# A change to a kernel

A Trainium2 kernel in raw Bass. Each change is traced through the code before it is run; then its result is given, and at the end why.

## The inputs

From the reference program:

~~~python
kernel_name = 'mk_seq_preln_d1_jaxref_r4_7b0c52'
~~~

The reference program's inputs, by name, type and shape:

~~~text
L0_attn_x: float32 [2, 2048, 256]
L0_attn_Wq: float32 [256, 256]
L0_attn_Wk: float32 [256, 256]
L0_attn_Wv: float32 [256, 256]
L0_attn_Wb: float32 [256, 4]
L0_attn_conv_q: float32 [256, 1, 4]
L0_attn_conv_k: float32 [256, 1, 4]
L0_attn_conv_v: float32 [256, 1, 4]
L0_attn_g: float32 [64]
L0_attn_Wo: float32 [256, 256]
L0_ffn_centroids: float32 [8, 256]
L0_ffn_routing_bias: float32 [8]
L0_ffn_Wfc_r: float32 [8, 1024, 256]
L0_ffn_Wproj_r: float32 [8, 256, 1024]
L0_ffn_Wfc_sh: float32 [2, 1024, 256]
L0_ffn_Wproj_sh: float32 [2, 256, 1024]
~~~

## The kernel

This version passes the check below. Parts that the changes do not touch are left out, as marked.

~~~python
from contextlib import ExitStack
import numpy as np
import concourse.bass as bass
from concourse import mybir
ALU = mybir.AluOpType
ACT = mybir.ActivationFunctionType
F32 = mybir.dt.float32
F16 = mybir.dt.float16
I32 = mybir.dt.int32
AX_X = mybir.AxisListType.X
P = 128
BATCH, SEQ, D = 2, 2048, 256
TOK = BATCH * SEQ
NH, HD = 4, 64
CH = 64
TAPS = 4
EPS = 1e-5
DB = D // P
GRP = 512
GT = GRP // P
GROUPS = TOK // GRP
ROUNDS = GROUPS // BATCH
GCH = GRP // CH
LEVELS = 6
FF = 1024
FB = FF // P
N_SH, N_RT, TOPK = 2, 8, 2
SLOTS = N_SH + N_RT
PIECE = 1024
PIECES = 2 * DB * FF // PIECE
SH_PIECES = N_SH * PIECES
RT_PIECES = N_RT * PIECES
# ... lines 33 to 36 left out
PROJ_ORDER = (2, 3, 6, 7, 4, 5, 0, 1)
CONV_ORDER = (2, 3, 4, 5, 0, 1)
XT = 256
SLOTS_A = 16
XB = XT // P
X_TILES = TOK // XT
TTOK = TOK // P
FULL_TILES = TOK * TOPK // XT
PAIR_TILES = N_RT * P // XT
R_TILES = FULL_TILES + PAIR_TILES
IDX_COLS = R_TILES * XB
X_SCALE = 256.0
W_SCALE = 256.0
# ... lines 50 to 52 left out
FED = 7
# ... lines 54 to 57 left out
G_EARLY, G_ROUTED = FED, FED + EARLY
G_FINAL = G_ROUTED + R_TILES
U_EARLY, U_ROUTED = N_SH * FED, N_SH * (FED + EARLY)
# ... lines 61 to 78 stand in the diff
class Ring:
    def __init__(self, banks, fills, sem_full, sem_empty):
        self.banks, self.fills = banks, fills
        self.at = {name: i for i, (name, _) in enumerate(fills)}
        self.sem_full, self.sem_empty = sem_full, sem_empty
        self.count = {e: sum(o == e for _, o in fills) for e in sem_empty}
        self.rank = [sum(o == e for _, o in fills[:i]) for i, (_, e) in enumerate(fills)]
    def bank(self, name):
        return self.banks[self.at[name] % len(self.banks)]
    def full(self, n, name):
        return self.sem_full, n * len(self.fills) + self.at[name] + 1
    def empty(self, n, name):
        i = self.at[name]
        e = self.fills[i][1]
        return self.sem_empty[e], n * self.count[e] + self.rank[i] + 1
    def free(self, n, name):
        i = self.at[name]
        if i >= len(self.banks):
            return self.empty(n, self.fills[i - len(self.banks)][0])
        last = [k for k in range(len(self.fills)) if k % len(self.banks) == i % len(self.banks)][-1]
# ... lines 99 to 108 stand in the diff
BACK_FILLS = (
    [("Y1", "act"), ("Z1", "dve")]
    + [(f"{w}{s - (w == 'XT')}", "dve" if w == "Z" else "act") for s in range(2, LEVELS) for w in ("Y", "XT", "Z")]
)
TAIL_FILLS = (
# ... lines 114 to 120 left out
AHEAD_FILLS = [(f"xnT{d}", "dve") for d in range(DB)]
DOWN_SLOTS = {1: (0, 0), 3: (0, 1), 5: (1, 0), 6: (1, 1)}
UP_SLOT = SLOTS_A - 4 * N_SH
class Tile:
    def __init__(self, g, rows=None, k=None, half=None):
        self.g, self.rows, self.k, self.half = g, rows, k, half
# ... lines 127 to 136 left out
    def turn(self):
# ... lines 138 to 156 left out
def early_tile(v):
    return Tile(G_EARLY + v, REST_ROWS[v])
# ... lines 159 to 165 left out
def late_units(eng, turn, up, down, between=None, spare=None, looped=L_TILES):
    units = [(early_tile(v), e) for v in range(EARLY) for e in range(N_SH)]
    units += [(routed_tile(i), 0) for i in range(L_TILES)]
    base = N_SH * EARLY
    def step(k):
        if k + 1 < len(units):
            up(*units[k + 1])
        if k + 2 < len(units) and units[k + 2][1] == 0:
            turn(units[k + 2][0])
        down(*units[k])
        if spare and k + 1 < len(LOADS):
            spare(k + 1)
        if between:
            between(k)
    turn(units[0][0])
    up(*units[0])
    if spare:
        spare(0)
    for k in range(base + PEELED):
        step(k)
    pairs = (looped - 2 - PEELED) // 2
    with eng.Fori(PEELED // 2, PEELED // 2 + pairs) as k:
        for j in range(2):
            up(looped_tile(k, j + 1), 0)
            turn(looped_tile(k, j + 2))
            down(looped_tile(k, j), 0)
    for k in range(base + PEELED + 2 * pairs, len(units)):
        step(k)
# ... lines 194 to 197 left out
for _v in range(FINAL):
    COMBOS += [("acc", PER_FINAL * _v + q) for q in range(PER_FINAL)]
    COMBOS += [("own", _v, c) for c in range(XB)]
# ... lines 201 to 211 stand in the diff
                extra(slot, t)
SPLIT_AT = [(8, 1), (9, 1), (13, 1), (14, 1), (8, 2), (9, 2), (13, 2), (14, 2)]
def build(nc, x, w_proj, conv_w, g_col, w_o, cent, bias, w_ffn,
          ident, lvl_masks, eye2, head_sel, head_ones, block_tri, row_iota, tile_iota, pref, lane_iota, col_iota, tok_base, part_iota, out):
    ctx = ExitStack()
    with ctx:
        def sb(name, shape, dt=F32):
# ... lines 219 to 224 left out
        ys_d = nc.dram_tensor("ys_d", (R_TILES * XT, D), F32).ap()
        W = sb("W", [P, SLOTS * PIECES, 2, PIECE], F16)
        arena = W[:, N_SH * PIECES:, :, :].rearrange("p a b c -> p (a b c)").bitcast(F32)
        late_room = sb("late_room", [P, 8192])
        arena_used = [0]
        def early(*shape):
            n = int(np.prod(shape))
            assert arena_used[0] + n <= N_RT * PIECES * PIECE, (arena_used, n)
            a = arena[:, arena_used[0]:arena_used[0] + n]
            arena_used[0] += n
            if len(shape) == 1:
                return a
            names = "abcd"[:len(shape)]
            return a.rearrange(f"p ({' '.join(names)}) -> p {' '.join(names)}",
                               **{k: s for k, s in zip(names[1:], shape[1:])})
        idt = sb("idt", [P, P])
        wstage = sb("wstage", [P, 2, PIECE])
        logits = sb("logits", [P, TTOK, N_RT])
        def carve(room, start, shape, dt=F32):
            n = int(np.prod(shape)) // (2 if dt == F16 else 1)
            a = room[:, start:start + n]
            a = a.bitcast(dt) if dt != F32 else a
            if len(shape) > 1:
                names = "abcd"[:len(shape)]
                a = a.rearrange(f"p ({' '.join(names)}) -> p {' '.join(names)}",
                                **{k: z for k, z in zip(names[1:], shape[1:])})
            return a, start + n
        late = 0
        xg, bt, yo, xs, hs = [], [], [], [], []
        for tiles, shape, dt in ((xg, (XB, D), F32), (bt, (XB, D), F32), (yo, (XB, D), F32),
                                 (xs, (2, DB, XT), F16), (hs, (2, FB, XT), F16)):
            for _ in range(2):
                tile, late = carve(late_room[:], late, shape, dt)
                tiles.append(tile)
# ... lines 259 to 279 stand in the diff
        eid = sb("eid", [P, XB * L_TILES], I32)
        pos_i = sb("pos_i", [P, 2, TTOK], I32)
        lane = sb("lane", [P, 2, TTOK], I32)
        col = sb("col", [P, 2, TTOK], I32)
# ... lines 284 to 286 left out
        at = 0
        acc, yrow = [], []
        for _ in range(ACCS):
            tile, at = carve(arena, at, (D,))
            acc.append(tile)
        for _ in range(YROWS):
            tile, at = carve(arena, at, (TOPK, D))
# ... lines 294 to 296 left out
        xnT = early(DB * GRP).bitcast(F16).rearrange("p (a d t) -> p a d t", a=2, d=DB)
        kr_room = early(GT * D)
        Kr = kr_room.rearrange("p (d t) -> p d t", d=DB)
        xn = kr_room.rearrange("p (k d) -> p k d", k=GT)
        KbT = early(DB, GRP)
        sqK = KbT
# ... lines 303 to 311 stand in the diff
            rooms.append(early(*shape))
        wo = early(DB, D)
        cen = early(DB, N_RT)
# ... lines 315 to 322 left out
        xl, _ = carve(late_room[:], 0, (GT, D))
# ... lines 324 to 348 left out
        rstd2 = early(GT)
        nmr2 = early(GT)
# ... lines 351 to 356 stand in the diff
        wo_scaled = sem("wo_scaled")
        xl_in = [sem(f"xl_in{b}") for b in range(BATCH)]
# ... lines 359 to 362 left out
        xn_ready = sem("xn_ready")
# ... lines 364 to 367 left out
        xnT_high = sem("xnT_high")
# ... lines 369 to 380 left out
        rnorm = sem("rnorm")
# ... lines 382 to 407 left out
        route_in = sem("route_in")
# ... lines 409 to 421 left out
        rw_high = sem("rw_high")
        rw_low = sem("rw_low")
        scored = sem("scored")
        route = sem("route")
        mask_ready = sem("mask_ready")
        ranked = sem("ranked")
        picked = sem("picked")
        tops_ready = sem("tops_ready")
        routed = sem("routed")
        lanes_hot = sem("lanes_hot")
        cols_hot = sem("cols_hot")
        cols_tagged = sem("cols_tagged")
        table_done = sem("table_done")
        idx_ready = sem("idx_ready")
# ... lines 436 to 443 left out
        fr = Ring([ps[:, b, :] for b in (0, 1)], FRONT_FILLS, sem("front_full"),
                  {"act": sem("front_act"), "dve": sem("front_dve")})
        bk = Ring([ps[:, b, :] for b in (2, 3)], BACK_FILLS, sem("back_full"),
                  {"act": sem("back_act"), "dve": sem("back_dve")})
        tl = Ring([ps[:, b, :] for b in (4, 7)], TAIL_FILLS, sem("tail_full"),
                  {"act": sem("tail_act"), "dve": sem("tail_dve")})
        ah = Ring([ps[:, 7, :]], AHEAD_FILLS, sem("ahead_full"), {"dve": sem("ahead_dve")})
# ... lines 451 to 482 left out
        def _(sp):
# ... lines 484 to 513 left out
            def load_tile(t):
                if t.turn >= 2:
                    sp.wait_ge(x_turned, t.turn - 1)
                sp.dma_start(xg[t.par], rows_of(x2n_d, t.rows)).then_inc(x_loaded[t.par], 16)
# ... lines 518 to 520 left out
            def load_piece(p):
                if p >= 2:
                    sp.wait_ge(rw_low, p - 1)
                else:
                    sp.wait_ge(w_split, SH_PIECES)
                src = w_ffn[SH_PIECES + p:SH_PIECES + p + 1].rearrange("a p n -> p (a n)")
                sp.dma_start(wstage[:, p % 2, :], src).then_inc(rw_in[p % 2], 16)
            PIECES_AT = {(6, 0): range(0, 4), (6, 1): range(4, 7), (6, 2): range(7, 8), (6, 3): range(8, 9),
                         (7, 0): range(9, 12), (7, 1): range(12, 15), (7, 2): range(15, 16)}
            for n in range(GROUPS):
                b = n % BATCH
# ... lines 532 to 537 stand in the diff
                    load_piece(p)
                if 0 <= n - 2 < FED:
# ... lines 540 to 542 left out
                sp.wait_ge(x2n_ready, GT * (n + 1))
                sp.dma_start(tokens(x2n_d, n), x2n).then_inc(tokens_out[b], 16)
# ... lines 545 to 548 left out
                sp.wait_ge(base_ready, n + 1)
                sp.dma_start(tokens(base_d, n), xr).then_inc(tokens_out[b], 16)
                for p in PIECES_AT.get((n, 3), ()):
# ... lines 552 to 566 stand in the diff
            load_base(early_tile(1))
            def load_before(k):
                for p in range(EP + 2 + sum(LOADS[:k + 1]), min(EP + 2 + sum(LOADS[:k + 2]), RT_PIECES)):
# ... lines 570 to 580 left out
            def store_routed(t):
                sp.wait_ge(y_out, t.unit() + 1)
                dst = ys_d[bass.ds(t.i * XT, XT), :].rearrange("(k p) d -> p k d", p=P)
# ... lines 584 to 622 left out
        def _(pool):
# ... lines 624 to 664 left out
            def ahead(slot, n, b):
# ... lines 666 to 673 left out
            def gather_static(i):
                t = routed_tile(i)
                pool.wait_ge(x_turned, t.turn - 1)
                for c in range(XB):
                    gather(t, c, idx[:, XB * i + c:XB * i + c + 1])
            def gather_looped(k, j):
                t = looped_tile(k, j)
                pool.wait_ge(x_turned, t.turn - 1)
                pool.tensor_copy(gath[:, j, :], idx[:, bass.ds(t.i * XB, XB)]).then_inc(gath_copied, 1)
                settled(pool, gath_copied, t.i - (PEELED - 1))
# ... lines 684 to 693 stand in the diff
                gather_static(i)
            pairs = (R_TILES - 2 - PEELED) // 2
# ... lines 696 to 700 left out
            def load_final(q):
                t = routed_tile(R_TILES + q)
                pool.wait_ge(x_turned, t.turn - 1)
# ... lines 704 to 724 left out
        def _(act):
# ... lines 726 to 732 left out
            def front(slot, n, b):
                def silu(m):
                    i = CONV_ORDER.index(m)
                    act.wait_ge(conv_step, 3 * DB * (TAPS - 1) * n + (TAPS - 1) * (i + 1))
                    at = conv_at(m, b)
                    act.activation(at, at, ACT.Silu).then_inc(silu_done, 1)
                    if m in (2, 3):
                        act.wait_ge(silu_done, 3 * DB * n + i + 1)
                        act.activation(sqK[:, m - DB], at, ACT.Square).then_inc(squares, 1)
                def project(m):
                    act.wait_ge(*fr.full(n, f"proj{m}"))
                    act.activation(pre[:, m, TAPS - 1:], fr.bank(f"proj{m}"), ACT.Copy,
                                   scale=1.0 / (X_SCALE * W_SCALE)).then_inc(pre_ready, 1)
                    act.activation(conv_at(m, b), fr.bank(f"proj{m}"), ACT.Copy,
                                   scale=cw_down[:, m:m + 1]).then_inc(fr.empty(n, f"proj{m}")[0], 1)
                def gate(d):
                    act.wait_ge(*fr.full(n, f"proj{3 * DB + d}"))
                    act.activation(th[b][:, d], fr.bank(f"proj{3 * DB + d}"), ACT.Tanh,
                                   scale=0.5 / (X_SCALE * W_SCALE)).then_inc(fr.empty(n, f"proj{3 * DB + d}")[0], 1)
# ... lines 752 to 757 left out
                if slot == 1:
                    if n >= 2:
                        act.wait_ge(*tl.empty(n - 2, f"ZK{DB - 1}"))
                    gate(0)
                if slot == 2:
# ... lines 763 to 776 stand in the diff
                    project(0)
                    silu(4)
                if slot == 6:
                    project(1)
# ... lines 781 to 803 left out
            def back(slot, n, b):
# ... lines 805 to 809 left out
            def tail(slot, n, b):
# ... lines 811 to 822 left out
                if slot == 11:
# ... lines 824 to 827 left out
                    for k in range(GT):
                        act.activation(x2n[:, k], xr[:, k], ACT.Identity, bias=nmr2[:, k:k + 1],
                                       scale=rstd2[:, k:k + 1]).then_inc(x2n_ready, 1)
                if slot == 13:
                    for d in range(DB):
                        put(tl, n, f"x2nT{d}", x2nT[:, d])
                if slot == 14 and n < FED:
                    act.wait_ge(*tl.empty(n, f"x2nT{DB - 1}"))
                    if n >= 2:
# ... lines 837 to 843 stand in the diff
                        act.wait_ge(*ah.full(n - 1, "xnT1"))
# ... lines 845 to 854 stand in the diff
                               scale=1.0 / (X_SCALE * W_SCALE)).then_inc(gelu_done, 1)
            def high(n, b, c):
                act.wait_ge(gelu_done, 4 * n + c + 1)
                act.activation(hs[b][:, 0, 2 * c:2 * c + 2].rearrange("p f t -> p (f t)"), up_bank(n, c),
                               ACT.Copy, scale=H_SCALE).then_inc(h_high, 1)
            def up_piece(slot, n, b):
# ... lines 861 to 867 left out
            def split_piece(slot, t):
                for p in range(SH_PIECES):
                    if (slot, t) == SPLIT_AT[p]:
                        act.wait_ge(w_in[p % 2], 16 * (p // 2 + 1))
                        act.activation(piece(p, 0), wstage[:, p % 2:p % 2 + 1, :], ACT.Copy, scale=W_SCALE).then_inc(w_high, 1)
            def split_high(p):
                act.wait_ge(rw_in[p % 2], 16 * (p // 2 + 1))
                if p == 0:
                    act.wait_ge(*fr.full(GROUPS - 1, "X"))
                    act.wait_ge(edges_kept, 2 * GROUPS)
                if p == EP // 2:
                    act.wait_ge(*bk.full(GROUPS - 1, f"Z{LEVELS - 1}"))
                    act.wait_ge(tt_ready, GROUPS)
                    act.wait_ge(masked, (LEVELS - 1) * GROUPS)
# ... lines 882 to 895 stand in the diff
                    act.wait_ge(route, 1)
                    act.activation(scr["bl"], scr["z"], ACT.Sigmoid).then_inc(scored, 1)
            run_attention(front, back, tail, ahead, up=up_piece, extra=extras)
            def x_high_half(t):
                act.wait_ge(x_turned, t.turn + 1)
                act.wait_ge(up_done, 4 * (t.unit() - (1 if t.routed else N_SH)))
                act.activation(xs[t.par][:, 0].rearrange("p d t -> p (d t)"), turn_bank, ACT.Copy,
                               scale=X_SCALE).then_inc(x_high, 1)
# ... lines 904 to 923 left out
        def _(pe):
# ... lines 925 to 935 left out
            def turn_back(ring, n, name, src, d):
                by_tile(ring, n, name, lambda to, k: pe.transpose(to, src[:, k, d * P:(d + 1) * P], idt[:]))
            def turn_out(ring, n, name, src, h):
                to = fill(ring, n, name)
                for k in range(2):
                    for d in range(DB):
                        last = pe.transpose(to[:, k * D + d * P:k * D + (d + 1) * P],
                                            src[:, d, (2 * h + k) * P:(2 * h + k + 1) * P], idt[:])
                last.then_inc(ring.sem_full, 1)
            def head_sums(dst, src):
                for k in range(GT):
                    for d in range(DB):
                        at = k * NH + d * (P // HD)
# ... lines 949 to 951 left out
            def front(slot, n, b):
                def project(m):
                    to = fill(fr, n, f"proj{m}")
                    parts = [(d, hw, hx) for d in range(DB) for hw, hx in ((0, 0), (0, 1), (1, 0))]
                    for q, (d, hw, hx) in enumerate(parts):
                        last = pe.matmul(to, wp[:, hw, d, m * P:(m + 1) * P], xnT[:, hx, d],
                                         start=(q == 0), stop=(q == len(parts) - 1))
                    last.then_inc(fr.sem_full, 1)
                if slot == 0:
                    if not n:
                        pe.wait_ge(wp_low, DB + 1)
                    for d in range(DB):
                        pe.wait_ge(*ah.empty(n, f"xnT{d}"))
                    project(2)
                    project(3)
# ... lines 967 to 981 stand in the diff
                        turn_back(fr, n, f"KT{d}", Kt[b], d)
# ... lines 983 to 1001 left out
            def back(slot, n, b):
# ... lines 1003 to 1018 left out
            def tail(slot, n, b):
# ... lines 1020 to 1057 left out
                if slot == 14:
                    for d in range(DB):
                        pe.wait_ge(*tl.empty(n, f"x2nT{d}"))
# ... lines 1061 to 1065 left out
                    last.then_inc(tl.sem_full, 1)
            def ahead(slot, n, b):
                if slot == 10:
# ... lines 1069 to 1076 stand in the diff
                    parts = [(d, hw, hx) for d in range(DB) for hw, hx in ((0, 0), (0, 1), (1, 0))]
                    for q, (d, hw, hx) in enumerate(parts):
# ... lines 1079 to 1097 left out
            def up_piece(slot, n, b):
# ... lines 1099 to 1110 left out
            def down_piece(slot, n, b):
# ... lines 1112 to 1118 left out
            def rank_rows():
                pe.wait_ge(kept, 1)
                pe.wait_ge(mask_ready, 1)
                maskf = scr["mask"].rearrange("p t e -> p (t e)")
# ... lines 1123 to 1138 stand in the diff
                if not isinstance(t.g, int) or t.turn:
                    pe.wait_ge(x_low, t.turn)
                for d in range(DB):
                    for c in range(XB):
                        last = pe.transpose(turn_bank[:, d * XT + c * P:d * XT + (c + 1) * P],
                                            xg[t.par][:, c, d * P:(d + 1) * P], idt[:])
                last.then_inc(x_turned, 1)
            def slot_of(t, e):
# ... lines 1147 to 1152 stand in the diff
                n = t.unit(e)
                if t.routed and isinstance(t.g, int) and t.i == 0:
# ... lines 1155 to 1160 stand in the diff
                    if paired(t):
                        up_pair(n, c, slots, xs[t.par])
                    else:
# ... lines 1164 to 1179 stand in the diff
            dve.wait_ge(const_in, CONSTS_IN)
            for d in range(DB):
                dve.tensor_scalar(wo[:, d], wo[:, d], gcol[:, d:d + 1], None, ALU.mult).then_inc(wo_scaled, 1)
            dve.tensor_scalar(cw_down, cw[:, :, TAPS - 1], 1.0 / (X_SCALE * W_SCALE), None, ALU.mult).then_inc(wp_low, 1)
            for a in range(DB):
                dve.wait_ge(wp_high, a + 1)
                dve.scalar_tensor_tensor(wp[:, 1, a], wp_stage[:, a], W_SCALE, wp[:, 0, a],
                                         ALU.mult, ALU.subtract).then_inc(wp_low, 1)
# ... lines 1188 to 1197 left out
            def by_head(a):
                return a.unsqueeze(2).to_broadcast([P, a.shape[-1], HD])
            def heads(a):
                return a.rearrange("p k (h e) -> p (k h) e", h=NH)
            def bank_heads(a):
                return a.rearrange("p (g e) -> p g e", e=HD)
            def front(slot, n, b):
                def convolve(m):
                    i = CONV_ORDER.index(m)
                    at = 3 * DB * (TAPS - 1) * n + (TAPS - 1) * i
                    dve.wait_ge(*fr.empty(n, f"proj{m}"))
                    if i == 0:
                        dve.wait_ge(hist_saved, n + 1)
                    for t in range(TAPS - 1):
                        if t:
# ... lines 1213 to 1231 stand in the diff
                if slot == 8:
                    dve.wait_ge(*fr.empty(n, f"proj{PROJ - 1}"))
# ... lines 1234 to 1252 left out
            def back(slot, n, b):
# ... lines 1254 to 1261 left out
            def tail(slot, n, b):
# ... lines 1263 to 1334 left out
                if slot == 8:
                    dve.wait_ge(xr_in[b], 16 * (it + 1))
                    for h in range(2):
                        name = f"attn{h}"
                        dve.wait_ge(*tl.full(n, name))
                        part = xr[:, 2 * h:2 * h + 2].rearrange("p k d -> p (k d)")
# ... lines 1341 to 1347 left out
                if slot == 14:
                    dve.wait_ge(*tl.full(n, "logits"))
                    at = b * (TTOK // BATCH) + GT * it
                    dve.tensor_copy(logits[:, at:at + GT, :],
                                    tl.bank("logits")[:, 0:GT * N_RT].rearrange("p (k e) -> p k e", e=N_RT)).then_inc(tl.empty(n, "logits")[0], 1)
                    if n < FED:
                        dve.wait_ge(fed_high, n + 1)
                        dve.scalar_tensor_tensor(xs[n % 2][:, 1], x2nT[:, :, 0:XT], X_SCALE, xs[n % 2][:, 0],
                                                 ALU.mult, ALU.subtract).then_inc(fed_low, 1)
            def ahead(slot, n, b):
                if slot == 3:
                    dve.wait_ge(xl_in[b], 16 * (n // BATCH + 1))
                    layer_stats(n, xl, bn, mv, rstd, stats)
# ... lines 1361 to 1371 stand in the diff
                dve.scalar_tensor_tensor(lo, up_bank(n, c), H_SCALE, hi, ALU.mult, ALU.subtract).then_inc(h_low, 1)
            def y_shared(t, e):
# ... lines 1374 to 1384 left out
            def up_piece(slot, n, b):
# ... lines 1386 to 1388 left out
            def down_piece(slot, n, b):
# ... lines 1390 to 1399 left out
            def then(ins, s=route):
                step[0] += 1
                ins.then_inc(route, 1)
                dve.wait_ge(route, step[0])
# ... lines 1404 to 1411 left out
                then(dve.tensor_reduce(r["mx"], r["tmp"], AX_X, ALU.max))
# ... lines 1413 to 1415 left out
            def router(part):
# ... lines 1417 to 1427 left out
                if part == 1:
# ... lines 1429 to 1433 left out
                    then(dve.tensor_tensor(r["cmp"], whole, steps, ALU.is_gt))
                    then(dve.tensor_reduce(r["nb"], r["cmp"], AX_X, ALU.add))
                    then(dve.tensor_scalar(r["used"], r["nb"], float(XT), None, ALU.mult))
                    then(dve.tensor_tensor(r["half"], r["inc"][:, TTOK - 1, :], r["used"], ALU.is_gt))
                    full, halves = r["ends"][:, 0:N_RT], r["ends"][:, N_RT:2 * N_RT]
                    then(dve.tensor_tensor_scan(r["tb"], r["onec"][:, 0:N_RT], r["nb"], 0.0, ALU.mult, ALU.add))
                    then(dve.tensor_tensor_scan(halves, r["onec"][:, 0:N_RT], r["half"], 0.0, ALU.mult, ALU.add))
                    then(dve.tensor_scalar(full, r["tb"], float(XB), None, ALU.mult))
                    then(dve.tensor_scalar(r["first"], r["tb"][:, N_RT - 1:N_RT], float(FULL_TILES), float(XB), ALU.max, ALU.mult))
                    then(dve.tensor_scalar(halves, halves, r["first"], None, ALU.add))
# ... lines 1444 to 1454 left out
                if part == 2:
                    for c, hot in enumerate(("oh1", "oh2")):
                        then(dve.tensor_tensor(r["tmp"], r[hot], r["pos"], ALU.mult))
                        then(dve.tensor_reduce(r["p12"][:, c], r["tmp"], AX_X, ALU.add))
                    then(dve.tensor_scalar(pos_i[:], r["p12"], -1.0, float(IDX_COLS * P - 1), ALU.mult, ALU.add))
                    then(dve.tensor_scalar(lane[:], pos_i[:], P - 1, None, ALU.bitwise_and))
                    then(dve.tensor_copy(r["lanef"], lane[:]))
# ... lines 1462 to 1477 stand in the diff
                if part == 5:
                    units = r["tc"].unsqueeze(2).to_broadcast([P, IDX_COLS, 2 * N_RT])
                    ends = r["ends"].unsqueeze(1).to_broadcast([P, IDX_COLS, 2 * N_RT])
                    then(dve.tensor_tensor(r["cmpt"], ends, units, ALU.is_le))
                    then(dve.tensor_reduce(r["es"], r["cmpt"], AX_X, ALU.add))
                    then(dve.tensor_tensor(r["behind"], r["first"].to_broadcast([P, IDX_COLS]), r["tc"], ALU.is_le))
                    then(dve.scalar_tensor_tensor(r["es"], r["behind"], -float(N_RT), r["es"], ALU.mult, ALU.add))
                    then(dve.tensor_scalar(r["es"], r["es"], float(N_RT - 1), None, ALU.min))
                    dve.tensor_scalar(eid[:, 0:IDX_COLS], r["es"], float(PIECES), float(SH_PIECES), ALU.mult, ALU.add).then_inc(routed, 1)
                    for e in range(N_SH):
                        own = eid[:, IDX_COLS:XB * L_TILES].rearrange("p (v e c) -> p v e c", e=N_SH, c=XB)[:, :, e]
# ... lines 1489 to 1495 stand in the diff
                        then(dve.tensor_tensor(r["tmp"], r[hot], r["sc"], ALU.mult))
                        then(dve.tensor_reduce(r["s12"][:, c], r["tmp"], AX_X, ALU.add))
                    dve.tensor_tensor(score_diff[:], r["s12"][:, 0], r["s12"][:, 1], ALU.subtract).then_inc(picked, 1)
            def split_low(p):
                dve.wait_ge(rw_high, p + 1)
                dve.scalar_tensor_tensor(piece(SH_PIECES + p, 1), wstage[:, p % 2:p % 2 + 1, :], W_SCALE,
                                         piece(SH_PIECES + p, 0), ALU.mult, ALU.subtract).then_inc(rw_low, 1)
            def extras(slot, t):
# ... lines 1504 to 1511 stand in the diff
                hi, lo = (xs[t.par][:, q].rearrange("p d t -> p (d t)") for q in range(2))
                dve.scalar_tensor_tensor(lo, turn_bank, X_SCALE, hi, ALU.mult, ALU.subtract).then_inc(x_low, 1)
            def unit_of(t, e):
                n, b = t.unit(e), t.unit_par(e)
# ... lines 1516 to 1521 stand in the diff
                combo, slot = COMBOS[k], k % YROWS
                dve.wait_ge(y_in[slot], 16 * TOPK * (k // YROWS + 1))
# ... lines 1524 to 1529 left out
                for c in range(TOPK):
                    if c:
                        dve.wait_ge(combined, TOPK * k + c)
# ... lines 1533 to 1564 left out
    heads = (i[:, None] // HD == i[None, :] // HD).astype(np.float32)
# ... lines 1566 to 1571 left out
    before = np.stack([(i[:, None] < i[None, :]), np.ones((P, P))], axis=1).astype(np.float32)
# ... lines 1573 to 1576 left out
        "row_iota": row(XT * np.arange(X_TILES) + P), "tile_iota": row(IDX_COLS - 1 - np.arange(IDX_COLS)),
# ... lines 1578 to 1585 left out
    up = np.concatenate([i["L0_ffn_Wfc_sh"], i["L0_ffn_Wfc_r"]]).transpose(0, 2, 1)
    down = np.concatenate([i["L0_ffn_Wproj_sh"], i["L0_ffn_Wproj_r"]]).transpose(0, 2, 1)
    up = up.reshape(SLOTS, DB, P, PIECE)
    down = down.reshape(SLOTS, FB, P, D).transpose(0, 2, 1, 3).reshape(SLOTS, P, PIECES // 2, PIECE).transpose(0, 2, 1, 3)
# ... lines 1590 to 1613 left out
~~~

## The check

Each version is built for the chip and then run in the instruction-level simulator with its race detector on. The run must end, and the outputs must be finite and agree with the reference within bounds. A version can fail by a data race, a semaphore race, a deadlock, NaN or inf, wrong values, a read of memory that it has not written, or a refusal by the build. The simulator fills memory that was never written with NaN and refuses most reads of bytes that still belong to an earlier tile.

## Change 1, to the kernel above

~~~diff
--- before.py
+++ after.py
@@ -61,18 +61,18 @@
 U_FINAL = U_ROUTED + R_TILES
 PEELED = 8
 L_TILES = R_TILES + N_SH * FINAL
-TABLE_STEP = 3
+TABLE_STEPS = (2, 4)
 LANE_TILES = 8
-LANES_HOT = TOPK * TTOK // LANE_TILES
+LANES_HOT = TTOK // LANE_TILES
 EP = 16
-ROUTER_AT = [(0, GROUPS + 3), (7, GROUPS + 3)]
-RANK_AT = (6, GROUPS + 3)
-ROUTER_STEPS = {0: (2,), 1: (3,), 2: (4, 5), 3: (6,)}
+ROUTER_AT = (0, GROUPS + 3)
+ROUTER_STEPS = {0: (2,), 1: (3,), 2: (5,), 3: (4,), 4: (6,)}
+CONST_ROOM = RT_PIECES * PIECE - 2 * GRP
 EARLY_AT = {(slot, t): (SLOTS_A // 2) * (t - GROUPS - 1) + slot // 2
             for t in (GROUPS + 1, GROUPS + 2) for slot in range(1, SLOTS_A, 2)}
-LOADS = [1, 1, 1, 0, 0, 3, 3, 3, 3, 1]
-TABLE_ROOM = (RT_PIECES - 13) * PIECE
-TABLE_PIECE = RT_PIECES - 13
+LOADS = [1, 1, 1, 2, 1, 2, 2, 2, 2, 2]
+TABLE_PIECE = RT_PIECES - 8
+TABLE_ROOM = TABLE_PIECE * PIECE
 assert EP + sum(LOADS) == RT_PIECES and len(LOADS) == N_SH * EARLY
 def pieces_of(k):
     return range(EP + sum(LOADS[:k]), EP + sum(LOADS[:k + 1]))
@@ -99,10 +99,10 @@
         e = self.fills[last][1]
         return self.sem_empty[e], n * self.count[e] - (self.count[e] - self.rank[last] - 1)
 FRONT_FILLS = (
-    [(f"proj{m}", "act") for m in PROJ_ORDER[:5]]
-    + [("ssq", "act")]
-    + [(f"proj{m}", "act") for m in PROJ_ORDER[5:]]
+    [(f"proj{m}", "act") for m in PROJ_ORDER[:6]]
+    + [("ssq", "act"), (f"proj{PROJ_ORDER[6]}", "act")]
     + [(f"tokK{h}", "dve") for h in range(2)]
+    + [(f"proj{PROJ_ORDER[7]}", "act")]
     + [(f"KT{d}", "act") for d in range(DB)]
     + [("AT", "dve"), ("edges", "act"), ("X", "act")]
 )
@@ -201,11 +201,12 @@
 assert len(COMBOS) == TTOK
 def token_tile(combo):
     return ACC_TILES[combo[1]] if combo[0] == "acc" else XB * REST_ROWS[EARLY + combo[1]] + combo[2]
-def run_attention(front, back, tail, ahead, down=None, up=None, extra=None):
+def run_attention(front, back, tail, ahead, down=None, up=None, extra=None, lead=False):
     for t in range(GROUPS + 4):
         for slot in range(SLOTS_A):
-            for stage, n, last in ((back, t - 2, GROUPS), (tail, t - 3, GROUPS), (front, t - 1, GROUPS), (ahead, t, GROUPS),
-                                   (down, t - 5, FED), (up, t - 4, FED)):
+            own = ((back, t - 2, GROUPS), (tail, t - 3, GROUPS), (front, t - 1, GROUPS), (ahead, t, GROUPS))
+            fed = ((down, t - 5, FED), (up, t - 4, FED))
+            for stage, n, last in (fed + own if lead else own + fed):
                 if stage and 0 <= n < last:
                     stage(slot, n, n % BATCH)
             if extra:
@@ -259,21 +260,26 @@
         assert late <= 8192
         at = TABLE_ROOM
         scr = {}
-        for name, shape, dt in (("laneh", (TOPK * TTOK, P), F16), ("colh", (2, TOPK * TTOK, IDX_COLS), F16),
-                                ("lanec", (P,), F32), ("colc", (IDX_COLS,), F32), ("tilec", (TTOK,), F32),
-                                ("partc", (1,), F32), ("lanef", (TOPK, TTOK), F32), ("colf", (TOPK, TTOK), F32),
-                                ("partrow", (IDX_COLS,), F32)):
-            scr[name], at = carve(arena, at, shape, dt)
+        for name, shape in (("lanef", (TOPK, TTOK)), ("colf", (TOPK, TTOK)), ("partrow", (IDX_COLS,)),
+                            ("s12", (2, TTOK)), ("p12", (2, TTOK))):
+            scr[name], at = carve(arena, at, shape)
         picks = [(name, (TTOK, N_RT)) for name in ("z", "bl", "mask", "inc", "pos", "over")]
         scr["cmpt"], _ = carve(arena, at, (IDX_COLS, 2 * N_RT))
         assert IDX_COLS * 2 * N_RT <= len(picks) * TTOK * N_RT
-        for name, shape in (*picks, ("rc", (2, P)), ("prefc", (N_RT,)), ("biasc", (N_RT,)), ("kc", (X_TILES,)),
-                            ("tc", (IDX_COLS,)), ("onec", (TTOK,)), ("sc", (TTOK, N_RT)),
+        for name, shape in (*picks, ("onec", (TTOK,)),
                             ("oh1", (TTOK, N_RT)), ("oh2", (TTOK, N_RT)), ("tmp", (TTOK, N_RT)),
-                            ("m", (TTOK,)), ("mx", (TTOK,)), ("s12", (2, TTOK)),
-                            ("p12", (2, TTOK)), ("cmp", (N_RT, X_TILES)), ("nb", (N_RT,)), ("tb", (N_RT,)),
+                            ("m", (TTOK,)), ("mx", (TTOK,)), ("nb", (N_RT,)), ("tb", (N_RT,)),
                             ("used", (N_RT,)), ("half", (N_RT,)), ("start", (N_RT,)), ("shift", (N_RT,)),
-                            ("ends", (2 * N_RT,)), ("first", (1,)), ("es", (IDX_COLS,)), ("behind", (IDX_COLS,))):
+                            ("ends", (2 * N_RT,)), ("first", (1,))):
+            scr[name], at = carve(arena, at, shape)
+        scr["cmp"], _ = carve(arena, at, (N_RT, X_TILES))
+        for name, shape in (("laneh", (TTOK, P)), ("colh", (2, TTOK, IDX_COLS))):
+            scr[name], at = carve(arena, at, shape, F16)
+        assert at <= CONST_ROOM
+        at = CONST_ROOM
+        for name, shape in (("rc", (2, P)), ("prefc", (N_RT,)), ("biasc", (N_RT,)), ("kc", (X_TILES,)), ("tc", (IDX_COLS,)),
+                            ("lanec", (P,)), ("colc", (IDX_COLS,)), ("tilec", (TTOK,)), ("partc", (1,)),
+                            ("sc", (TTOK, N_RT)), ("es", (IDX_COLS,)), ("behind", (IDX_COLS,))):
             scr[name], at = carve(arena, at, shape)
         assert at <= N_RT * PIECES * PIECE
         score_diff = sb("score_diff", [P, TTOK])
@@ -303,9 +309,9 @@
         hist = [early(3 * DB, TAPS - 1) for _ in range(BATCH)]
         masks = early(LEVELS, P)
         CT = early(LEVELS - 1, GT, P)
-        Y = early(GT, P)
+        Y, room = carve(arena, CONST_ROOM, (GT, P))
         AT = Y
-        XTr = early(GT, P)
+        XTr, room = carve(arena, room, (GT, P))
         X, QT, VT, KT, Kt, th = ([early(*shape)] for shape in ((GT, P), (DB, GRP), (DB, GRP), (DB, GRP), (GT, D), (DB, GRP)))
         assert arena_used[0] > EP * PIECE
         for rooms, shape in ((X, (GT, P)), (QT, (DB, GRP)), (VT, (DB, GRP)), (KT, (DB, GRP)), (Kt, (GT, D)), (th, (DB, GRP))):
@@ -351,6 +357,7 @@
         ssq = early(GT * NH)
         esq = early(DB * GCH * BATCH)
         oss = early(GT * NH)
+        assert arena_used[0] <= CONST_ROOM
         ps = ctx.enter_context(nc.psum_tensor("ps", [P, 8, 512], F32))
         const_in = sem("const_in")
         consts_made = sem("consts_made")
@@ -532,6 +539,15 @@
                 if n:
                     sp.wait_ge(tokens_out[1 - b], 32 * ((n + 1) // 2))
                 sp.dma_start(xr, tokens(x, n)).then_inc(xr_in[b], 16)
+                if n == GROUPS - 1:
+                    sp.wait_ge(xn_ready, GT * GROUPS)
+                    load_tile(early_tile(0))
+                    load_tile(early_tile(1))
+                    sp.wait_ge(*bk.full(GROUPS - 1, f"Z{LEVELS - 1}"))
+                    for dst, src in ((scr["rc"], block_tri), (scr["prefc"], pref), (scr["biasc"], bias),
+                                     (scr["kc"], row_iota), (scr["tc"], tile_iota), (scr["lanec"], lane_iota),
+                                     (scr["colc"], col_iota), (scr["tilec"], tok_base), (scr["partc"], part_iota)):
+                        sp.dma_start(dst, src).then_inc(route_in, 16)
                 if 0 <= n - 1 < FED:
                     load_base(fed_tile(n - 1))
                 for p in PIECES_AT.get((n, 0), ()):
@@ -552,15 +568,7 @@
                     load_piece(p)
             for b in range(BATCH):
                 sp.wait_ge(tokens_out[b], 32 * ROUNDS)
-            sp.wait_ge(xn_ready, GT * GROUPS)
-            load_tile(early_tile(0))
-            load_tile(early_tile(1))
             load_base(early_tile(0))
-            sp.wait_ge(*tl.empty(GROUPS - 1, "logits"))
-            for dst, src in ((scr["rc"], block_tri), (scr["prefc"], pref), (scr["biasc"], bias),
-                             (scr["kc"], row_iota), (scr["tc"], tile_iota), (scr["lanec"], lane_iota),
-                             (scr["colc"], col_iota), (scr["tilec"], tok_base), (scr["partc"], part_iota)):
-                sp.dma_start(dst, src).then_inc(route_in, 16)
             for p in range(EP, EP + 2):
                 load_piece(p)
             store_acc(fed_tile(FED - 1))
@@ -684,10 +692,9 @@
                 for c in range(XB):
                     gather(t, c, gath[:, j, c:c + 1])
             for c in range(TOPK):
-                half = scr["colh"][:, 0, TTOK * c:TTOK * (c + 1)]
-                if not c:
-                    pool.wait_ge(cols_tagged, 1)
-                pool.tensor_tensor(half, half, scr["tilec"].unsqueeze(2).to_broadcast([P, TTOK, IDX_COLS]),
+                hot = scr["colh"][:, 0]
+                pool.wait_ge(cols_tagged, c + 1)
+                pool.tensor_tensor(hot, hot, scr["tilec"].unsqueeze(2).to_broadcast([P, TTOK, IDX_COLS]),
                                    ALU.mult).then_inc(cols_hot, 1)
             pool.wait_ge(idx_ready, 1)
             for i in range(PEELED):
@@ -763,14 +770,14 @@
                     gate(1)
                     silu(2)
                 if slot == 3:
-                    silu(3)
                     if n >= 2:
                         act.wait_ge(v_products, n - 1)
                     project(4)
                 if slot == 4:
+                    silu(3)
+                    project(5)
                     act.wait_ge(*fr.full(n, "ssq"))
                     act.copy(ssq, fr.bank("ssq")[:, 0:GT * NH]).then_inc(fr.empty(n, "ssq")[0], 1)
-                    project(5)
                 if slot == 5:
                     if n >= 2:
                         act.wait_ge(o_ready, n - 1)
@@ -837,7 +844,7 @@
                         act.wait_ge(up_done, 4 * N_SH * (n - 1))
                     act.activation(xs[n % 2][:, 0], x2nT[:, :, 0:XT], ACT.Copy, scale=X_SCALE).then_inc(fed_high, 1)
             def ahead(slot, n, b):
-                if slot == 9:
+                if slot == 8:
                     act.wait_ge(nmr_ready, n + 1)
                     if n:
                         act.wait_ge(*fr.full(n - 1, "tokK1"))
@@ -845,10 +852,10 @@
                     for k in range(GT):
                         act.activation(xn[:, k], xl[:, k], ACT.Identity, bias=nmr[:, k:k + 1],
                                        scale=rstd[:, k:k + 1]).then_inc(xn_ready, 1)
-                if slot == 10:
-                    for d in range(DB):
-                        act.wait_ge(*ah.full(n, f"xnT{d}"))
-                        act.activation(xnT[:, 0, d], ah.bank(f"xnT{d}"), ACT.Copy, scale=X_SCALE).then_inc(xnT_high, 1)
+                if slot in (10, 11):
+                    d = slot - 10
+                    act.wait_ge(*ah.full(n, f"xnT{d}"))
+                    act.activation(xnT[:, 0, d], ah.bank(f"xnT{d}"), ACT.Copy, scale=X_SCALE).then_inc(xnT_high, 1)
             def gelu(n, c):
                 act.wait_ge(up_done, 4 * n + c + 1)
                 act.activation(up_bank(n, c), up_bank(n, c), ACT.Gelu,
@@ -882,14 +889,14 @@
                     act.wait_ge(v_products, GROUPS - 1)
                     act.wait_ge(o_ready, GROUPS - 1)
                 if p == TABLE_PIECE:
-                    act.wait_ge(table_done, 1)
+                    act.wait_ge(picked, 1)
                 act.activation(piece(SH_PIECES + p, 0), wstage[:, p % 2:p % 2 + 1, :], ACT.Copy,
                                scale=W_SCALE).then_inc(rw_high, 1)
             def extras(slot, t):
                 split_piece(slot, t)
                 if (slot, t) in EARLY_AT:
                     split_high(EARLY_AT[slot, t])
-                if (slot, t) == ROUTER_AT[0]:
+                if (slot, t) == ROUTER_AT:
                     act.wait_ge(kept, 1)
                     act.wait_ge(route_in, 16 * ROUTE_IN)
                     act.activation(scr["sc"], logits[:], ACT.Sigmoid).then_inc(scored, 1)
@@ -967,15 +974,15 @@
                 if 1 <= slot <= 3:
                     project((6, 7, 4)[slot - 1])
                 if slot == 4:
+                    project(5)
                     pe.wait_ge(squares, DB * (n + 1))
                     head_sums(fill(fr, n, "ssq"), sqK).then_inc(fr.sem_full, 1)
-                    project(5)
                 if slot == 5:
                     project(0)
+                    turn_out(fr, n, "tokK0", Kr, 0)
                 if slot == 6:
+                    turn_out(fr, n, "tokK1", Kr, 1)
                     project(1)
-                    for h in range(2):
-                        turn_out(fr, n, f"tokK{h}", Kr, h)
                 if slot == 7:
                     pe.wait_ge(*fr.empty(n, "tokK1"))
                     for d in range(DB):
@@ -1069,8 +1076,8 @@
                     pe.wait_ge(xn_ready, GT * (n + 1))
                     if n >= 3:
                         pe.wait_ge(*tl.empty(n - 3, "attn1"))
-                    for d in range(DB):
-                        turn_back(ah, n, f"xnT{d}", xn, d)
+                if slot in (10, 11):
+                    turn_back(ah, n, f"xnT{slot - 10}", xn, slot - 10)
             def up_part(n, c, slot, x_halves):
                 for f in range(2):
                     cols = slice((2 * c + f) * P, (2 * c + f + 1) * P)
@@ -1123,16 +1130,13 @@
                 pe.matmul(rank_bank[:, 0:TTOK * N_RT], scr["rc"][:, 0], maskf, start=True, stop=True)
                 pe.matmul(rank_bank[:, TTOK * N_RT:2 * TTOK * N_RT], scr["rc"][:, 1], maskf,
                           start=True, stop=True).then_inc(ranked, 1)
-            def rank_at(slot, t):
-                if (slot, t) == RANK_AT:
-                    rank_rows()
-            run_attention(front, back, tail, ahead, down=down_piece, up=up_piece, extra=rank_at)
-            def table():
-                pe.wait_ge(lanes_hot, LANES_HOT)
-                pe.wait_ge(cols_hot, TOPK)
-                for q in range(TOPK * TTOK):
+            run_attention(front, back, tail, ahead, down=down_piece, up=up_piece, lead=True)
+            def table(c):
+                pe.wait_ge(lanes_hot, LANES_HOT * (c + 1))
+                pe.wait_ge(cols_hot, c + 1)
+                for q in range(TTOK):
                     last = pe.matmul(rank_bank[:, 0:2 * IDX_COLS].rearrange("p (a n) -> p a n", a=2), scr["laneh"][:, q], scr["colh"][:, :, q],
-                                     start=(q == 0), stop=(q == TOPK * TTOK - 1))
+                                     start=(c == 0 and q == 0), stop=(c == TOPK - 1 and q == TTOK - 1))
                 last.then_inc(table_done, 1)
             def turn(t):
                 pe.wait_ge(*x_there(t))
@@ -1147,6 +1151,7 @@
                 if t.routed:
                     return pe.value_load(eid[0:1, bass.ds(XB * t.i + e, 1)], min_val=0, max_val=(SLOTS - 1) * PIECES)
                 return e
+            pair_slots = {}
             def paired(t):
                 return t.routed and isinstance(t.g, int) and t.i < PAIR_TILES
             def up(t, e):
@@ -1155,6 +1160,8 @@
                     pe.wait_ge(routed, 1 + N_SH)
                     pe.wait_ge(rw_low, RT_PIECES)
                 slots = [slot_of(t, c) for c in range(XB)] if paired(t) else [slot_of(t, e)]
+                if paired(t):
+                    pair_slots[t.i] = slots
                 pe.wait_ge(x_low, t.turn + 1)
                 for c in range(4):
                     pe.wait_ge(h_low, 4 * n + (c - 3))
@@ -1164,16 +1171,19 @@
                         up_part(n, c, slots[0], xs[t.par])
             def down(t, e):
                 n, b = t.unit(e), t.unit_par(e)
-                slots = [slot_of(t, c) for c in range(XB)] if paired(t) else [slot_of(t, e)] * XB
+                slots = pair_slots[t.i] if paired(t) else [slot_of(t, e)] * XB
                 pe.wait_ge(h_low, 4 * n + 4)
                 pe.wait_ge(y_out, n - 1)
                 for c in range(XB):
                     last = down_part(b, c, slots[c])
                 last.then_inc(down_done, 1)
+            def spare(k):
+                if k == 0:
+                    rank_rows()
             def between(k):
-                if k == TABLE_STEP:
-                    table()
-            late_units(pe, turn, up, down, between)
+                if k in TABLE_STEPS:
+                    table(TABLE_STEPS.index(k))
+            late_units(pe, turn, up, down, between, spare)
         @block.vector
         def _(dve):
             dve.wait_ge(consts_made, CONSTS_MADE)
@@ -1213,19 +1223,20 @@
                             dve.wait_ge(conv_step, at + t)
                         dve.scalar_tensor_tensor(conv_at(m, b), pre[:, m, t:t + GRP], cw[:, m, t:t + 1],
                                                  conv_at(m, b), ALU.mult, ALU.add).then_inc(conv_step, 1)
-                if slot in (1, 2):
-                    convolve(CONV_ORDER[slot - 1])
+                if slot in (1, 3):
+                    convolve(CONV_ORDER[slot // 2])
                 if slot == 4:
                     convolve(4)
                 if slot == 5:
                     convolve(5)
+                if slot in (5, 6):
+                    h = slot - 5
+                    name = f"tokK{h}"
+                    dve.wait_ge(rnorm, n + 1)
+                    dve.wait_ge(*fr.full(n, name))
+                    dve.tensor_tensor(heads(Kt[b][:, 2 * h:2 * h + 2]), bank_heads(fr.bank(name)),
+                                      by_head(ssq[:, 2 * NH * h:2 * NH * (h + 1)]), ALU.mult).then_inc(fr.empty(n, name)[0], 1)
                 if slot == 6:
-                    dve.wait_ge(rnorm, n + 1)
-                    for h in range(2):
-                        name = f"tokK{h}"
-                        dve.wait_ge(*fr.full(n, name))
-                        dve.tensor_tensor(heads(Kt[b][:, 2 * h:2 * h + 2]), bank_heads(fr.bank(name)),
-                                          by_head(ssq[:, 2 * NH * h:2 * NH * (h + 1)]), ALU.mult).then_inc(fr.empty(n, name)[0], 1)
                     convolve(0)
                 if slot == 7:
                     convolve(1)
@@ -1361,11 +1372,11 @@
                 if slot == 6:
                     dve.wait_ge(rstd_ready, n + 1)
                     dve.scalar_tensor_tensor(nmr, mv[:, :, 0], -1.0, rstd, ALU.mult, ALU.mult).then_inc(nmr_ready, 1)
-                if slot == 10:
-                    for d in range(DB):
-                        dve.wait_ge(xnT_high, DB * n + d + 1)
-                        dve.scalar_tensor_tensor(xnT[:, 1, d], ah.bank(f"xnT{d}"), X_SCALE, xnT[:, 0, d],
-                                                 ALU.mult, ALU.subtract).then_inc(ah.empty(n, f"xnT{d}")[0], 1)
+                if slot in (10, 11):
+                    d = slot - 10
+                    dve.wait_ge(xnT_high, DB * n + d + 1)
+                    dve.scalar_tensor_tensor(xnT[:, 1, d], ah.bank(f"xnT{d}"), X_SCALE, xnT[:, 0, d],
+                                             ALU.mult, ALU.subtract).then_inc(ah.empty(n, f"xnT{d}")[0], 1)
             def low(n, b, c):
                 dve.wait_ge(h_high, 4 * n + c + 1)
                 hi, lo = (hs[b][:, q, 2 * c:2 * c + 2].rearrange("p f t -> p (f t)") for q in range(2))
@@ -1462,16 +1473,16 @@
                     then(dve.tensor_scalar(col[:], pos_i[:], 7, None, ALU.logical_shift_right))
                     then(dve.tensor_copy(r["colf"], col[:]))
                 hot, tagged = r["colh"][:, 0], r["colh"][:, 1]
-                if part == 3:
-                    own = r["colf"].rearrange("p c t -> p (c t)").unsqueeze(2).to_broadcast([P, TOPK * TTOK, IDX_COLS])
-                    then(dve.tensor_tensor(hot, r["colc"].unsqueeze(1).to_broadcast([P, TOPK * TTOK, IDX_COLS]), own,
-                                           ALU.is_equal))
+                if part in (3, 4):
+                    c = part - 3
+                    if c:
+                        dve.wait_ge(table_done, 1)
+                    own = r["colf"][:, c].unsqueeze(2).to_broadcast([P, TTOK, IDX_COLS])
+                    then(dve.tensor_tensor(hot, r["colc"].unsqueeze(1).to_broadcast([P, TTOK, IDX_COLS]), own, ALU.is_equal))
                     dve.tensor_scalar(tagged, hot, r["partc"], None, ALU.mult).then_inc(cols_tagged, 1)
-                if part in (2, 4):
-                    c = part // 2 - 1
                     for q in range(TTOK // LANE_TILES):
                         tiles = slice(LANE_TILES * q, LANE_TILES * (q + 1))
-                        dve.tensor_tensor(r["laneh"][:, TTOK * c + LANE_TILES * q:TTOK * c + LANE_TILES * (q + 1)],
+                        dve.tensor_tensor(r["laneh"][:, tiles],
                                           r["lanec"].unsqueeze(1).to_broadcast([P, LANE_TILES, P]),
                                           r["lanef"][:, c, tiles].unsqueeze(2).to_broadcast([P, LANE_TILES, P]),
                                           ALU.is_equal).then_inc(lanes_hot, 1)
@@ -1489,7 +1500,7 @@
                         dve.tensor_scalar(own, r["tc"][:, 0:XB * FINAL].rearrange("p (v c) -> p v c", c=XB), 0.0, float(e * PIECES),
                                           ALU.mult, ALU.add).then_inc(routed, 1)
                 if part == 6:
-                    dve.wait_ge(table_done, 1)
+                    dve.wait_ge(table_done, TOPK)
                     then(dve.tensor_copy(r["partrow"], rank_bank[:, IDX_COLS:2 * IDX_COLS]))
                     dve.tensor_tensor(idx[:], rank_bank[:, 0:IDX_COLS], r["partrow"], ALU.add).then_inc(idx_ready, 1)
                     for c, hot in enumerate(("oh1", "oh2")):
@@ -1504,8 +1515,8 @@
                 split_piece(slot, t)
                 if (slot, t) in EARLY_AT:
                     split_low(EARLY_AT[slot, t])
-                if (slot, t) in ROUTER_AT:
-                    router(ROUTER_AT.index((slot, t)))
+                if (slot, t) == ROUTER_AT:
+                    router(0)
             run_attention(front, back, tail, ahead, down=down_piece, up=up_piece, extra=extras)
             def x_low_half(t):
                 dve.wait_ge(x_high, t.turn + 1)
@@ -1516,6 +1527,8 @@
                 for c in range(4):
                     low(n, b, c)
             def split(k):
+                if k == 0:
+                    router(1)
                 for p in pieces_of(k):
                     split_low(p)
             def combine(k):
~~~

### Trace

1. Diff in order.
- Constants: `TABLE_STEPS`, `LANES_HOT`=4, one `ROUTER_AT`, new `ROUTER_STEPS`, `CONST_ROOM`, `LOADS`, `TABLE_PIECE`=24.
- `FRONT_FILLS`: ssq and tokK move among the projections, banks 0 and 1.
- `run_attention`: a `lead` order.
- Scratch: new layout, half-size `laneh`/`colh`, constants in `CONST_ROOM`.
- `Y`/`XTr`: carved from `CONST_ROOM`, with a new assert.
- SP: early tile loads and constant DMAs move into n=7.
- Pool: one multiply per choice.
- ACT: `silu(3)`, `project(5)`, xn at slot 8, xnT at slots 10/11, `picked` replaces `table_done`.
- PE: matching front and ahead moves, `lead`, two tables, `pair_slots`, rank rows in `spare`.
- DVE: convolve, tokK and xnT slots, router parts 3/4/6, `router(1)` in `split`.

2. Space. PIECES=4, RT_PIECES=32, arena 32768 words, CONST_ROOM=31744. R_TILES=32+4=36 and IDX_COLS=72. Constants: 256+8+8+16+72+128+72+32+1+256+72+72=993, under 1024. Scratch starts at 24576: 64+64+72+64+64=328, picks 1536, the next list 929, giving 27369. `laneh` adds 2048 and `colh` 2304, giving 31721, which is 23 words below `assert at <= CONST_ROOM`. `Y` and `XTr` left the early list with 1024 words, so the early total that fitted 32768 fits 31744.

3. Overlays. `cmp` shares words with `laneh`. `cmp` is consumed in part 1 by `then(dve.tensor_reduce(r["nb"], r["cmp"], ...))` and `laneh` is first written in part 3. `cmpt` (1152 words) covers z, bl, mask, inc and part of pos. Part 5 comes after part 2, which last reads pos, and part 6 reads partrow, oh1, oh2, tmp, sc and s12, all outside it.

4. Can the constant DMAs overwrite live `Y`/`XTr`? SP waits for `bk.full(GROUPS - 1, "Z5")`. Z5 is the last entry of `BACK_FILLS`, so every PE read of either buffer has completed, PE matmuls completing in order. The AT of group 7 precedes its back stage. This closes. `sc` is written only after `route_in`.

5. Does SP block at n=7? Before it come the stores of group 6, which tail makes at t=9. Z5 of group 7 is also t=9. The xr of group 7, already issued, is needed at t=10, and the base of fed tile 6 at t=11. No cycle is visible. Early tile loads reuse `xl`'s words (late_room 0 to 1024), guarded by `xn_ready` at GT*8. Their DRAM rows: at n=6 `tokens_out[1]` reached 96 and at n=7 `tokens_out[0]` reaches 128, so groups 0 to 6 are stored. `REST_ROWS` is left out; only rows of group 7 would be unsafe.

6. Moved waits. Formerly route_in was issued after `tokens_out[b], 32 * ROUNDS`, so DVE's router(0), behind `scored` and `route_in`, was also behind group 7's stores of `x2n` and `xr`. Now route_in precedes those stores. Router(0) at t=11 slot 0 and router(1) write words 24904 to about 27497. Are `x2n` or `xr` there? Their allocation is left out, as are the incrementer of `kept`, for which ACT waits, and the early lines of the router. This is a real possible race that printed lines do not settle. Words above that are written in part 3, which follows `split_low(16)`, hence rw_in of `load_piece(16)`, issued after the tokens_out waits; that part closes.

7. Front ring. Indexes: proj2,3,6,7,4,5 = 0..5, ssq 6, proj0 7, tokK0 8, tokK1 9, proj1 10, KT0 11. PE issues exactly this: slot 4 proj5, ssq; slot 5 proj0, tokK0; slot 6 tokK1, proj1. ACT empties proj4, proj5, ssq, proj0, proj1 in that rank order. tokK0 needs ssq emptied (ACT slot 4), tokK1 needs proj0 (ACT slot 5), proj1 needs tokK0 (DVE slot 5), KT0 needs tokK1 (DVE slot 6). DVE waits for `rnorm` at slot 5; its producer is left out. If it lay on ACT behind project(1) it would be circular, but nothing printed puts it there.

8. Convolve: slots 1 and 3 give `CONV_ORDER[0]` and `[1]`, then 4, 5, 0, 1, so conv_step counts stay in order. silu(3) at ACT slot 4 waits for slot 3's work. PE waits for squares after project(5), and ACT makes squares before its project(5).

9. Does xn at slot 8 or xnT overwrite something? `fr.full(n - 1, "tokK1")` proves the Kr reads. tokK1 no longer implies that proj1 has read xnT, but xnT high waits for `ah.full(n, "xnT0")`, a PE increment issued at slot 10 after proj1 at slot 6. The Trainium skill's TensorE page says matmuls complete in program order. xnT1 needs xnT0 emptied by DVE at slot 10, which closes. The tail's own waits on bank 7 are left out.

10. `lead=True` puts PE's fed pieces before its own stages. Down waits for h_low of the preceding trip's up pieces, and up for earlier chunks, by the slots printed. No same-slot need of PE's own later stage shows.

11. Tables. DVE part 3 at k=1: hot, tagged (cols_tagged 1), four lanes. Pool raises cols_hot to 1. PE table(0) at k=2 waits for 4 and 1. DVE part 4 at k=3 waits for `table_done, 1` before rewriting hot, tagged and laneh; counts become 8 and 2. PE table(1) at k=4 omits start, so it adds to bits set by table(0). DVE part 6 waits for 2. PE's between(4) needs nothing of DVE's between(4). Another start in rank_bank's bank between k=2 and k=4 would clear bits, as the Trainium skill's PSUM page says; the waits imply four up banks, two y banks and one turn bank, leaving one for the rank. The bank lines are left out.

12. Rank rows: PE spare(0) follows up(units[0]), whose waits are on `x_low` from DVE's turn of the same tile and on earlier h_low. DVE router(1) is in split(0) after its own up. Both sides match. `ranked` precedes `lanes_hot`, so the DVE read of rank_bank precedes table(0).

13. Loads: the sums are 1,2,3,5,6,8,10,12,14,16. Piece 24 falls in pieces_of(6), at the end of step 5, and waits for `picked` from between(4). Pieces 16 to 23 lie below the scratch. SP's largest wait in load_before(4) concerns piece 23, which is free of picked. idx and the own writes precede picked on DVE's queue.

14. `pair_slots[t.i]` is set in up(t) before down(t), only for static i below 4. The PE loads are values for W offsets unchanged between the two.

15. Weighing. No certain fault shows. The riskiest new access is the router scratch write against group 7's unfinished `x2n`/`xr` stores (step 6), which would be a data race if the hidden addresses meet and kept does not order them. The overwrite of `Y` by constants is closed by `bk.full(GROUPS - 1, "Z5")`. The forecast is a narrow pass, with the race as the main alternative.

Verdict before the run: it passes the check (chance of passing: 58 in 100).

### Result

The version passed the check. It also gave the right result on a Trainium2 chip.

## Why change 1 passed

A near version failed with a data race:

~~~text
RaceCondition: Single-core race (core 0)
WRITE(W) without proper synchronization with prior op READ(W) which is DVE instruction #832, but this WRITE is only synchronized with DVE instructions through #829.
Prior Instruction I-15583 : DVE TensorTensor wait:S[route]>=58 out=[dt.int32@idx_set:[[72, 128], [1, 72]]] in=[dt.float32@ps_set+3584:[[4096, 128], [1, 72]], dt.float32@W_set+32896:[[40960, 128], [1, 72]]] op=AluOpType.add  update:S[idx_ready]++1
Current Instruction I-2326 : ACT Activation wait:S[table_done]>=2 out=[dt.float16@W_set+65536:[[81920, 128], [1, 1024]]] in=[dt.float32@wstage_set:[[2048, 128], [1, 1024]], 0, 256, 0] func=ActivationFunctionType.Copy  update:S[rw_high]++1
~~~

From that version to this one:

~~~diff
--- before.py
+++ after.py
@@ -890,5 +890,5 @@
                     act.wait_ge(o_ready, GROUPS - 1)
                 if p == TABLE_PIECE:
-                    act.wait_ge(table_done, TOPK)
+                    act.wait_ge(picked, 1)
                 act.activation(piece(SH_PIECES + p, 0), wstage[:, p % 2:p % 2 + 1, :], ACT.Copy,
                                scale=W_SCALE).then_inc(rw_high, 1)
~~~

The easiest place to break is the reuse of W's scratch by routed piece `TABLE_PIECE`, now 24. Its arena words are 24576 to 25599. The new layout puts `lanef`, `colf`, `partrow`, `s12` and `p12` there (24576 to 24903), and part 6 still uses `partrow` and `s12` after the table matmuls.

The near version waited for `table_done` at `TOPK`. The message shows the result: the DVE add I-15583 reads `partrow` at `W_set+32896` in fp32 words (8192 + 24704), while ACT's I-2326 writes from fp16 element 65536, the same word as 32768, after `table_done>=2`. `table_done` says PE has finished, not DVE. The staging chain does not help: `load_piece(24)` waits for `rw_low` 23, met by `split_low(22)` in `spare(5)`, ahead of part 6 in `between(4)`.

`act.wait_ge(picked, 1)` closes it. `picked` is incremented by the last part 6 instruction, which itself reads `s12`. The add that reads `partrow` raises `idx_ready`, not `route`, so no `then` waits on it by name; it stands earlier in DVE's one in-order queue, and that order is what covers it. It makes no cycle, since `split(6)` follows `between(4)` on DVE. The rule comes from the code and the message.

Before the change, piece 19 began at `laneh`, 4096 words read only by the table matmuls. `partrow` lay in piece 27, whose load needed a `split_low` issued after part 6, so `table_done` sufficed.

The trace in hindsight. The forecast was right. Step 13 decided it: piece 24 in `pieces_of(6)`, `picked` from `between(4)`. It never named `partrow` or `s12` as the words at stake, though, and step 15 ranked another access as riskiest. Steps 5, 6, 7, 9, 10 and 11 rested wholly or partly on left-out lines, and step 11's bank count was inferred; the message's `ps_set+3584` is bank 7. The pass settles, for the check, the doubts over `x2n`/`xr` against the router scratch, `REST_ROWS` and the producer of `rnorm`. The chip run shows a right result, not the absence of a race.

To carry over. When a scratch layout is repacked under memory that is later overwritten, list which buffers now lie in the first overwritten piece and check that the guarding semaphore comes from their last reader, not from an earlier stage such as the matmul that feeds it.
